# A change to a kernel

A Trainium2 kernel in Tile. Each change is traced through the code before it is run; then its result is given, and at the end why.

## The inputs

From the reference program:

~~~python
kernel_name = 'mk_seq_postln_d1_jaxref_r4_d1c03f'
~~~

The reference program's inputs, by name, type and shape:

~~~text
L0_attn_hidden_state: float32 [2, 1024, 512]
L0_attn_Wq: float32 [512, 512]
L0_attn_bq: float32 [512]
L0_attn_Wk: float32 [512, 128]
L0_attn_bk: float32 [128]
L0_attn_Wv: float32 [512, 128]
L0_attn_bv: float32 [128]
L0_attn_Wo: float32 [512, 512]
L0_attn_bo: float32 [512]
L0_ffn_gate_w: float32 [32, 512]
L0_ffn_w_gate_up: float32 [32, 512, 704]
L0_ffn_w_down: float32 [32, 352, 512]
L0_ffn_ws_gate_up: float32 [512, 1408]
L0_ffn_ws_down: float32 [704, 512]
~~~

## The kernel

This version passes the check below. Parts that the changes do not touch are left out, as marked.

~~~python
from collections import defaultdict
from contextlib import ExitStack
import concourse.bass as bass
import concourse.tile as tile
from concourse import mybir
from concourse.bass import ds, ts
from concourse.masks import make_identity, make_upper_triangular
from concourse._compat import with_exitstack
F32 = mybir.dt.float32
F32R = mybir.dt.float32r
F16 = mybir.dt.float16
BF16 = mybir.dt.bfloat16
I32 = mybir.dt.int32
U32 = mybir.dt.uint32
AF = mybir.ActivationFunctionType
ALU = mybir.AluOpType
# ... lines 17 to 23 stand in the diff
NT = T // P
KC = D // P
NH, NG, HD = 32, 8, 16
TB = 512
NBLK, BT = T // TB, TB // P
E, K, C, I = 32, 6, 96, 352
GR, EG, TG = 8, 4, 3
SH = 2 * I
NSF = 6
SCALE = 16.0
# ... lines 34 to 40 stand in the diff
    const = ctx.enter_context(tc.tile_pool(name="const", bufs=1))
    mem = ctx.enter_context(tc.tile_pool(name="mem", bufs=1))
    sp = ctx.enter_context(tc.tile_pool(name="sp", bufs=3))
    dram = ctx.enter_context(tc.tile_pool(name="dram", bufs=1, space=DRAM))
    psum = ctx.enter_context(tc.tile_pool(name="psum", bufs=1, space=PSUM))
    def s4(shape, dtype, name):
# ... lines 47 to 53 stand in the diff
    def dtile(name, shape, dtype=F32):
        return dram.tile(shape, dtype, tag=name, name=name)
    x1_d = dtile("x1_d", [NROW, XW])
    acc_d = dtile("acc_d", [NROW, D])
    x1T_d = [dtile(f"x1T_d{k}", [P, KC, TB]) for k in range(NBLK)]
    qd = [[dtile(f"qd{k}_{c}", [3, P, TB], BF16) for c in range(KC)] for k in range(NBLK)]
    kd = [dtile(f"kd{b}", [3, P, S], BF16) for b in range(NB)]
    od = [dtile(f"od{i}", [P, TB]) for i in range(4)]
    rd = [dtile(f"rd{i}", [4, TB]) for i in range(4)]
    wsrc = a["wqkv"].rearrange("(c p) n -> p c n", p=P)
    xsrc = a["xT"].rearrange("(c p) t -> p c t", p=P)
    def fetch_pairs(name, src):
        tiles = []
        for h in range(2):
            st = s4([P, 2, 512], F32, f"{name}{h}")
            nc.sync.dma_start(out=st, in_=src[:, ts(h, 2), :])
            tiles.append(st)
# ... lines 71 to 79 stand in the diff
    nc.sync.dma_start(out=bo_sb, in_=a["bo"].broadcast_to([P, D]))
    gw_sb = fixed_tile("gw_sb", [P, KC, E])
    nc.sync.dma_start(out=gw_sb, in_=a["gwT"].rearrange("(c p) e -> p c e", p=P))
    ident = fixed_tile("ident", [P, P])
    make_identity(nc, ident)
    identb = fixed_tile("identb", [P, P], BF16)
    nc.vector.tensor_copy(identb, ident)
    estack = fixed_tile("estack", [P, E])
    nc.vector.tensor_reduce(estack, ident.rearrange("p (c e) -> p e c", e=E), AX.X, ALU.add)
    eps = fixed_tile("eps", [P, 1])
    nc.gpsimd.memset(eps, EPS)
    mhalf = fixed_tile("mhalf", [P, 1])
    nc.gpsimd.memset(mhalf, -0.5)
    V = []
    for b in range(NB):
        V.append([s4([P, 4, NG, 32], F32, f"v{b}_{h}") for h in range(2)])
        for h in range(2):
            nc.gpsimd.memset(V[b][h], 1.0)
    kpair = [s4([99, 2, S], BF16, f"kst{i}") for i in range(2)]
# ... lines 99 to 102 left out
    def split(pair, src, how="av"):
        hi, lo = pair
        if how[0] == "a":
            nc.scalar.copy(hi, src)
        elif how[0] == "v":
            nc.vector.tensor_copy(hi, src)
        else:
            nc.gpsimd.tensor_scalar(hi, src, 1.0, 0.0, ALU.mult, ALU.add)
        (nc.vector if how[1] == "v" else nc.gpsimd).tensor_tensor(lo, src, hi.bitcast(F32), ALU.subtract)
    def pair(name, n=512, rows=P):
        t = (s4 if n > 256 else s2)([P, 2, n], F32R, name)
        return t[:rows, 0, :], t[:rows, 1, :]
    def products(ps, weights, data):
        n = len(weights)
        k = 0
        for (wh, wl), (dh, dl) in zip(weights, data):
            for l, r in ((wh, dh), (wl, dh), (wh, dl)):
                nc.tensor.matmul(ps, lhsT=l, rhs=r, start=(k == 0), stop=(k == 3 * n - 1))
                k += 1
                yield 1
    def cut(p, cols):
        return p[0][:, cols], p[1][:, cols]
    wkv = [pair(f"wkv{c}", 256) for c in range(KC)]
    wq = [pair(f"wq{c}") for c in range(KC)]
    xs = {}
    def split_x(k, how):
# ... lines 129 to 140 stand in the diff
        yield from products(ps, w, xs[k])
        bias = b_sb[:, m : m + 1]
        if m == 1:
            vT = s2([P, TB], F32, f"vT{k}")
            nc.scalar.activation(vT, ps, AF.Identity, bias=bias)
            yield -1
# ... lines 147 to 156 stand in the diff
        if fast:
            nc.scalar.activation(p3[:, 0, :], ps, AF.Identity, bias=bias)
            nc.vector.scalar_tensor_tensor(r, ps, bias, p3[:, 0, :], ALU.add, ALU.subtract)
        else:
            q = s2([P, TB], F32, f"q{k}_{m}")
            nc.scalar.activation(q, ps, AF.Identity, bias=bias)
            nc.gpsimd.tensor_scalar(p3[:, 0, :], q, 1.0, 0.0, ALU.mult, ALU.add)
            nc.gpsimd.tensor_tensor(r, q, p3[:, 0, :], ALU.subtract)
        nc.gpsimd.tensor_scalar(p3[:, 1, :], r, 1.0, 0.0, ALU.mult, ALU.add)
        nc.gpsimd.tensor_tensor(p3[:, 2, :], r, p3[:, 1, :], ALU.subtract)
        if not fast:
            yield -2
        dst = kd[k // 2][:, :, ts(k % 2, TB)] if m == 0 else qd[k][m - 2]
        nc.sync.dma_start(out=dst.rearrange("n p t -> p n t"), in_=p3)
    units = [(k, g) for k in range(NBLK) for g in range(NG)]
    NU = len(units)
    done = defaultdict(int)
    qst, maxima, o_ps, chunk, att, x1T, kept = {}, {}, {}, {}, {}, {}, {}
    def fetch_stacks(u):
        k, g = units[u]
        src = kd[k // 2][:, ds(g * HD, HD), :]
        for r0, n, p in ((0, 3, 0), (48, 2, 1), (80, 1, 2)):
            nc.sync.dma_start(
                out=kst(u)[r0 : r0 + n * HD, :], in_=src[p : p + 1].broadcast_to([n, HD, S])
            )
        q = s4([99, 4, TB], BF16, f"qst{u}")
        qst[u] = q
        src = qd[k][g // 2][:, ts(g % 2, 64), :]
        for r0, n in ((0, 3), (48, 2), (80, 1)):
            nc.sync.dma_start(
                out=q[r0 : r0 + n * HD, :, :].rearrange("r j t -> r (j t)"),
                in_=src[0:n].rearrange("n (d j) t -> n d (j t)", j=4),
            )
    def max_steps(u, i):
        if i == 0:
            maxima[u] = sp.tile([P, 4, BT, 2], F32, tag="mx", name=f"mx{u}")
        qt = i // 2
        for j in (2 * (i % 2), 2 * (i % 2) + 1):
            for h in range(2):
                ps = bank("mx", [P, 512], f"pm{u}_{i}_{j}_{h}")
                nc.tensor.matmul(
                    ps, lhsT=qst[u][0:96, j, ts(qt, P)], rhs=kst(u)[0:96, ts(h, 512)], start=True, stop=True
                )
                nc.vector.tensor_reduce(maxima[u][:, j, qt, h : h + 1], ps, AX.X, ALU.max)
                yield
    def max_place(u):
        neg = sp.tile([P, 16], F32, tag="neg", name=f"neg{u}")
        nc.vector.tensor_reduce(
            neg, maxima.pop(u).rearrange("p j q h -> p (j q) h"), AX.X, ALU.max, negate=True
        )
        n3 = sp.tile([P, 3, 16], BF16, tag="n3", name=f"n3_{u}")
        nc.gpsimd.tensor_scalar(n3[:, 0, :], neg, 1.0, 0.0, ALU.mult, ALU.add)
        r = sp.tile([P, 16], F32, tag="nr", name=f"nr{u}")
        nc.gpsimd.tensor_tensor(r, neg, n3[:, 0, :], ALU.subtract)
# ... lines 211 to 216 stand in the diff
        nc.scalar.copy(nT, pt)
        yield
        nc.sync.dma_start(out=qst[u][96:99, :, :].rearrange("n j (q t) -> n (j q) t", t=P), in_=nT)
    def scores(u, kt, j, es):
        ps = bank("sc", [P, 512], f"ps{u}_{kt}_{j}")
        nc.tensor.matmul(ps, lhsT=kst(u)[:, ts(kt, P)], rhs=qst[u][:, j, :], start=True, stop=True)
        if j % 2 == 0:
            es.append(s4([P, 2, 512], F32, f"e{u}_{kt}_{j}"))
        nc.scalar.activation(es[-1][:, j % 2, :], ps, AF.Exp, scale=1.0 / HD**0.5)
    def weigh(u, kt, es):
        k, g = units[u]
        if kt == 0:
            o_ps[u] = bank("o", [P, TB], f"po{u}")
        for j in range(4):
            nc.tensor.matmul(
                o_ps[u][32 * j : 32 * j + 32, :],
                lhsT=V[k // 2][kt // 4][:, kt % 4, g, :],
                rhs=es[j // 2][:, j % 2, :],
                start=(kt == 0),
                stop=(kt == 7),
            )
    def leave(u):
        k, g = units[u]
        c, s = g // 2, g % 2
        half = slice(64 * s, 64 * s + 64)
        o = s2([P, TB], F32, f"o{u}")
        nc.scalar.copy(o, o_ps.pop(u))
        yield
        o_d, r_d = od[u % 4], rd[u % 4]
        nc.sync.dma_start(out=o_d, in_=o)
        yield
        rows = o_d.rearrange("(j r) t -> j r t", r=32)
        den = sp.tile([P, 16], F32, tag="den", name=f"den{u}")
        nc.sync.dma_start(out=den, in_=rows[:, HD, :].rearrange("j (q t) -> j q t", t=16))
        if s == 0:
# ... lines 252 to 263 stand in the diff
            nc.gpsimd.tensor_tensor(t, un, rec, ALU.mult)
            split(att[k, c], t, "pp")
            del chunk[k, c]
# ... lines 267 to 308 stand in the diff
        while done["x1T", k] < BT:
            yield -1
        for h in range(2):
            nc.sync.dma_start(out=x1T_d[k][:, ts(h, 2), :], in_=x1T[k][h])
        ps = bank("m", [P, TB], f"pr{k}")
        for c in range(KC):
            nc.tensor.matmul(
                ps[32 * c : 32 * c + 32, :],
                lhsT=gw_sb[:, c, :],
                rhs=x1T[k][c // 2][:, c % 2, :],
                start=True,
                stop=True,
            )
# ... lines 322 to 327 stand in the diff
            yield 2
        nc.vector.tensor_copy(logits[:, ts(k, BT), :], pl)
        done["logits", k] = 1
    def integers(name, n, base=0, step=1, channel=0, dtype=F32):
        i = s2([P, n], I32, f"{name}_i")
        nc.gpsimd.iota(i, pattern=[[step, n]], base=base, channel_multiplier=channel)
        f = fixed_tile(name, [P, n], dtype)
        nc.gpsimd.tensor_copy(f, i)
        return f
    col_e = integers("col_e", E)
    col_c = integers("col_c", C, dtype=F16)
    tok1 = integers("tok1", NT, base=1, step=P, channel=1)
    spare_row = integers("spare_row", 1, base=T, channel=1)
    tri32 = s2([P, P], F32, "tri32")
    make_upper_triangular(nc, tri32, val=1.0, diag=False)
    tri = fixed_tile("tri", [P, P], BF16)
    nc.gpsimd.tensor_copy(tri, tri32)
    ones = fixed_tile("ones", [P, P], BF16)
    nc.gpsimd.memset(ones, 1.0)
    taken = fixed_tile("taken", [P, NT + 1, E], BF16)
    nc.gpsimd.memset(taken[:, 0, :], 0.0)
    ids = fixed_tile("ids", [C, E])
    nc.gpsimd.memset(ids, 0.0)
    rows = fixed_tile("rows", [C, E], I32)
    def choose(k):
        def small(name, shape, dtype=F32):
            return sp.tile([P] + shape, dtype, tag=name, bufs=1, name=f"{name}{k}")
        while not done["logits", k]:
            yield -1
        lg = logits[:, ts(k, BT), :]
# ... lines 358 to 365 left out
            nc.vector.max_index(gi[:, t, :], gv[:, t, :], gs[:, t, :])
        gif = small("gif", [BT, TG])
        nc.vector.tensor_copy(gif, gi[:, :, 0:TG])
        one_g = small("one_g", [BT, TG, GR])
        nc.vector.tensor_tensor(
            one_g.rearrange("p t k g -> p (t k) g"),
            col_e[:, :GR].unsqueeze(1).broadcast_to([P, BT * TG, GR]),
            gif.rearrange("p t k -> p (t k)").unsqueeze(2).broadcast_to([P, BT * TG, GR]),
            ALU.is_equal,
        )
        keep_g = small("keep_g", [BT, GR])
        nc.vector.tensor_reduce(keep_g, one_g.rearrange("p t k g -> p t g k"), AX.X, ALU.add)
        masked = small("masked", [BT, E])
        nc.vector.tensor_tensor(
            masked.rearrange("p t (g e) -> p (t g) e", e=EG),
            lg.rearrange("p t (g e) -> p (t g) e", e=EG),
            keep_g.rearrange("p t g -> p (t g)").unsqueeze(2).broadcast_to([P, BT * GR, EG]),
            ALU.mult,
        )
        nc.vector.tensor_scalar(masked, masked, 0.0, None, ALU.add)
        tv = small("tv", [BT, 8])
        ti = small("ti", [BT, 8], U32)
        for t in range(BT):
            nc.vector.max(tv[:, t, :], masked[:, t, :])
            nc.vector.max_index(ti[:, t, :], tv[:, t, :], masked[:, t, :])
        tif = small("tif", [BT, K])
        nc.vector.tensor_copy(tif, ti[:, :, 0:K])
# ... lines 393 to 404 stand in the diff
            tif.rearrange("p t k -> p (t k)").unsqueeze(2).broadcast_to([P, BT * K, E]),
            ALU.is_equal,
        )
        sel = small("sel", [BT, E], BF16)
        with nc.allow_low_precision("zeros and ones"):
            nc.vector.tensor_reduce(sel, hot.rearrange("p (t k) e -> p t e k", k=K), AX.X, ALU.add)
        for t in range(BT):
            n = BT * k + t
            nc.vector.tensor_tensor(taken[:, n + 1, :], taken[:, n, :], sel[:, t, :], ALU.add)
        what = small("what", [BT * K, E], F16)
        for t in range(BT):
            n = BT * k + t
            nc.gpsimd.tensor_tensor(
                what[:, ts(t, K), :],
                hot[:, ts(t, K), :],
                tok1[:, n : n + 1].unsqueeze(2).broadcast_to([P, K, E]),
                ALU.mult,
            )
        yield -6
        nc.sync.dma_start(
            out=x1_d[ts(k, TB), D:XW].rearrange("(t p) e -> p t e", p=P), in_=ex
        )
        ps = bank("m", [P, BT, E], f"pos{k}")
        flat = ps.rearrange("p t e -> p (t e)")
        nc.tensor.matmul(flat, lhsT=tri, rhs=sel.rearrange("p t e -> p (t e)"), start=True, stop=False)
        nc.tensor.matmul(
            flat,
            lhsT=ones,
            rhs=taken[:, ts(k, BT), :].rearrange("p t e -> p (t e)"),
            start=False,
            stop=True,
        )
        yield 1
        pos = small("pos", [BT, E])
        nc.vector.tensor_copy(pos, ps)
        for t in range(BT):
            nc.vector.tensor_tensor(
                hot[:, ts(t, K), :],
                hot[:, ts(t, K), :],
                pos[:, t : t + 1, :].broadcast_to([P, K, E]),
                ALU.mult,
            )
        slot = small("slot", [BT * K], F16)
# ... lines 448 to 459 stand in the diff
        yield -4
        ps = bank("m", [P, E], f"ids{k}")
        n = BT * K
# ... lines 463 to 469 stand in the diff
            )
            yield 0.25
        nc.vector.tensor_tensor(ids, ids, ps[:C, :], ALU.add)
        if k == NBLK - 1:
            none = small("none", [E])
            nc.vector.tensor_scalar(none[:C], ids, 0.0, None, ALU.is_equal)
            nc.vector.tensor_scalar(none[:C], none[:C], spare_row[:C], None, ALU.mult)
            nc.vector.tensor_tensor(ids, ids, none[:C], ALU.add)
            nc.vector.tensor_scalar(ids, ids, -1.0, None, ALU.add)
# ... lines 479 to 510 stand in the diff
        sg = s2([P, TB], F32, f"ss{k}_{n}")
        nc.scalar.activation(sg[sl, :], pg[0:m, :], AF.Silu)
        nc.vector.tensor_tensor(sg[sl, :], pu[sl, :], sg[sl, :], ALU.mult)
        h = tuple(x[sl, :] for x in pair(f"sh{k}_{n}"))
        split(h, sg[sl, :], "av")
        hs[k, n] = h
# ... lines 517 to 529 stand in the diff
        src = a["wgu"][e].rearrange("(c p) n -> p c n", p=P)
        w1[e] = []
        for i, n in enumerate((2 * P, 2 * P, 2 * IC[2])):
            t = s4([P, KC, n], F32, f"w1_{e}_{i}")
            nc.sync.dma_start(out=t, in_=src[:, :, ds(2 * P * i, n)])
            w1[e].append(t)
        ta, tb = s4([P, 2, D], F32, f"w2a_{e}"), s2([P, D], F32, f"w2b_{e}")
        nc.sync.dma_start(out=ta, in_=a["wdn"][e, 0 : 2 * P, :].rearrange("(c p) n -> p c n", p=P))
        nc.sync.dma_start(out=tb[: IC[2], :], in_=a["wdn"][e, 2 * P : I, :])
        w2[e] = [ta[:, 0, :], ta[:, 1, :], tb[: IC[2], :]]
    def expert_gather(e):
        xg[e] = s4([C, XW], F32, f"xg{e}")
        nc.gpsimd.indirect_dma_start(
            out=xg[e],
            out_offset=None,
            in_=x1_d[:, :],
            in_offset=bass.IndirectOffsetOnAxis(ap=rows[:, e : e + 1], axis=0),
        )
    def expert_turn(e):
        ps = bank("m", [P, KC, C], f"pt{e}")
        for c in range(KC):
# ... lines 551 to 565 stand in the diff
                    nc.tensor.matmul(ps[:m, n, :], lhsT=w, rhs=xgT[e][:, c, :], start=(c == 0), stop=(c == KC - 1))
        sg = s2([P, 3, C], F32, f"se{e}")
        t = s4([P, 2, 3, C], F32R, f"he{e}")
        for m, n in ((P, slice(0, 2)), (IC[2], slice(2, 3))):
            nc.scalar.activation(sg[:m, n, :], pg[:m, n, :], AF.Silu)
            nc.vector.tensor_tensor(sg[:m, n, :], pu[:m, n, :], sg[:m, n, :], ALU.mult)
            split((t[:m, 0, n, :], t[:m, 1, n, :]), sg[:m, n, :], "vv")
        he[e] = [(t[:m, 0, n, :], t[:m, 1, n, :]) for n, m in enumerate(IC)]
    def expert_down(e):
        ps = bank("mx", [P, D], f"py{e}")
        for _ in products(ps[:C, :], he.pop(e), w2.pop(e)):
            pass
        y = s2([C, D], F32, f"ye{e}")
        nc.scalar.activation(y, ps[:C, :], AF.Copy, scale=xg[e][:, D + e : D + e + 1])
        nc.gpsimd.indirect_dma_start(
            out=acc_d[:, :],
            out_offset=bass.IndirectOffsetOnAxis(ap=rows[:, e : e + 1], axis=0),
            in_=y,
# ... lines 584 to 592 stand in the diff
        fixed[it].append(gen)
# ... lines 594 to 631 stand in the diff
    def events(it):
# ... lines 633 to 650 stand in the diff
            u, kt = divmod(it, 8)
            um, im = divmod(it + LEAD, 8)
            if im == 0 and 0 < um <= NU:
                begin(it, max_place(um - 1))
                events(it)
            steps = max_steps(um, im) if um < NU else iter(())
            es = []
            for j in range(4):
                if on:
                    scores(u, kt, j, es)
                next(steps, None)
                if j == 1:
                    background(it, 2.5 if on else 7)
            next(steps, None)
# ... lines 665 to 740 stand in the diff
        return np.asarray(inputs[name])
    x = given("L0_attn_hidden_state").reshape(T, D)
    def queries(w):
        return w.reshape(-1, 4, 2, 4, HD).transpose(0, 1, 2, 4, 3).reshape(-1, D)
    wq, bq = queries(given("L0_attn_Wq")), queries(given("L0_attn_bq"))
    wsgu = given("L0_ffn_ws_gate_up")
    order = np.concatenate(
        [np.arange(n * P, min(n * P + P, SH)) + i * SH for n in range(NSF) for i in range(2)]
    )
    cols = np.concatenate([np.arange(0, 2 * P), I + np.arange(0, 2 * P), np.arange(2 * P, I), I + np.arange(2 * P, I)])
    arrays = {
        "x": x,
        "xT": x.T,
        "wqkv": np.concatenate([given("L0_attn_Wk"), given("L0_attn_Wv"), wq], axis=1),
        "bqkv": np.concatenate([given("L0_attn_bk"), given("L0_attn_bv"), bq[0]]).reshape(6, P).T,
        "wo": given("L0_attn_Wo"),
        "bo": given("L0_attn_bo").reshape(1, D),
# ... lines 758 to 761 left out
        "wsdn": given("L0_ffn_ws_down"),
    }
    return {f"in_{n}": np.ascontiguousarray(v) for n, v in arrays.items()}
def kernel(**inputs):
    import concourse.bacc as bacc
    from concourse.bass_utils import run_bass_kernel_spmd
# ... lines 768 to 773 left out
    args["out"] = nc.dram_tensor("out_0", (T, D), F32, kind="ExternalOutput").ap()
# ... lines 775 to 777 left out
    return r.results[0]["out_0"].reshape(NB, S, D)
~~~

## The check

Each version is built for the chip and then run in the instruction-level simulator with its race detector on. The run must end, and the outputs must be finite and agree with the reference within bounds. A version can fail by a data race, a semaphore race, a deadlock, NaN or inf, wrong values, a read of memory that it has not written, or a refusal by the build. The simulator fills memory that was never written with NaN and refuses most reads of bytes that still belong to an earlier tile. Tile gives a tile its slot at its first write; tiles of one tag take their slots in the order in which the code first writes them, while other ready work may be reordered; a deadlock over slots is found when the kernel is built. The race detector takes semaphore waits and drains, with what follows from them, as order. Queue order serves between TensorE's matmuls and transposes, except in the row-tile case below; on another engine it does not order a compute instruction's write after an earlier compute instruction's read, whatever the distance. It also counts as data races, when nothing orders them, two engines on one PSUM bank and 32-partition quadrant, reads included; two matmuls from different row tiles of one tiling mode into one bank and quadrant; and two Pool instructions in which different Q7 cores both read or both write the same 16 partitions, the cores being counted from each operand's start partition. A wait on an engine's compute instruction covers its earlier compute instructions. Most reads of SBUF or PSUM bytes last written under another tensor's name are refused, padding included.

## Change 1, to the kernel above

~~~diff
--- before.py
+++ after.py
@@ -17,7 +17,7 @@
 AX = mybir.AxisListType
 PSUM = bass.MemoryType.PSUM
 DRAM = bass.MemoryType.DRAM
-PE, SP = mybir.EngineType.PE, mybir.EngineType.SP
+ENGINES = {getattr(mybir.EngineType, n) for n in ("PE", "SP", "Activation", "DVE", "Pool")}
 P = 128
 NB, S, D = 2, 1024, 512
 T = NB * S
@@ -34,7 +34,8 @@
 EPS = 1e-5
 XW = D + E
 NROW = T + C
-LEAD = 13
+EL = 6
+LEAD = 12
 @with_exitstack
 def attention_moe_kernel(ctx: ExitStack, tc: tile.TileContext, a: dict):
     nc = tc.nc
@@ -47,7 +48,11 @@
         return mem.tile(shape, dtype, tag="s4", bufs=NS4, name=name)
     def s2(shape, dtype, name):
         return mem.tile(shape, dtype, tag="s2", bufs=NS2, name=name)
+    turns = []
     def bank(tag, shape, name, dtype=F32):
+        if tag == "m" and turns:
+            turns.append(turns.pop(0))
+            tag = turns[0]
         return psum.tile(shape, dtype, tag=tag, bufs={"sc": 3, "mx": 3, "o": 1, "m": 1}[tag], name=name)
     def fixed_tile(name, shape, dtype=F32):
         return const.tile(shape, dtype, tag=name, name=name)
@@ -71,9 +76,8 @@
         return [tiles[c // 2][:, c % 2, :] for c in range(KC)]
     st_kv = s4([P, KC, 2 * P], F32, "st_kv")
     nc.sync.dma_start(out=st_kv, in_=wsrc[:, :, 0 : 2 * P])
-    st_x = {0: fetch_pairs("st_x0", xsrc[:, :, 0:TB])}
+    st_x = {k: fetch_pairs(f"st_x{k}", xsrc[:, :, ts(k, TB)]) for k in range(2)}
     st_q = fetch_pairs("st_q", wsrc[:, :, 2 * P :])
-    st_x[1] = fetch_pairs("st_x1", xsrc[:, :, TB : 2 * TB])
     b_sb = fixed_tile("b_sb", [P, 6])
     nc.sync.dma_start(out=b_sb, in_=a["bqkv"])
     bo_sb = fixed_tile("bo_sb", [P, D])
@@ -129,12 +133,6 @@
         xs[k] = [pair(f"x{k}_{c}") for c in range(KC)]
         for c in range(KC):
             split(xs[k][c], st_x[k][c], how)
-    for c in range(KC):
-        split(wkv[c], st_kv[:, c, :])
-    split_x(0, "av")
-    for c in range(KC):
-        split(wq[c], st_q[c], "ap")
-    split_x(1, "av")
     def project_in(k, m, fast, tag="m"):
         w = [cut(wkv[c], ts(m, P)) if m < 2 else cut(wq[c], ts(m - 2, P)) for c in range(KC)]
         ps = bank(tag, [P, TB], f"pp{k}_{m}")
@@ -147,10 +145,10 @@
             pt = bank(tag, [P, BT, P], f"pvt{k}")
             for i in range(BT):
                 nc.tensor.transpose(pt[:, i, :], vT[:, ts(i, P)], ident)
+                yield 1
             nc.scalar.copy(
                 V[k // 2][k % 2][:, :, :, 0:HD], pt.rearrange("p i (g d) -> p i g d", d=HD)
             )
-            yield 4
             return
         p3 = s4([P, 3, TB], BF16, f"p3_{k}_{m}")
         r = s2([P, TB], F32, f"r{k}_{m}")
@@ -211,6 +209,7 @@
         nc.gpsimd.tensor_scalar(n3[:, 1, :], r, 1.0, 0.0, ALU.mult, ALU.add)
         nc.gpsimd.tensor_tensor(n3[:, 2, :], r, n3[:, 1, :], ALU.subtract)
         yield
+        yield
         pt = bank("mx", [48, P], f"pn{u}", BF16)
         nc.tensor.transpose(pt, n3.rearrange("p n c -> p (n c)"), identb)
         nT = sp.tile([48, P], BF16, tag="nT", name=f"nT{u}")
@@ -252,12 +251,13 @@
             chunk[k, c] = s2([P, TB], F32, f"un{k}_{c}"), s2([P, TB], F32, f"rec{k}_{c}")
         un, rec = chunk[k, c]
         nc.sync.dma_start(out=un[half, :], in_=rows[:, 0:HD, :])
+        yield
         rden = sp.tile([P, 16], F32, tag="rden", name=f"rden{u}")
         nc.vector.reciprocal(rden, den)
-        yield
         nc.sync.dma_start(out=r_d.rearrange("j (q t) -> (j q) t", t=16), in_=rden)
         yield
         nc.sync.dma_start(out=rec[half, :], in_=r_d.unsqueeze(1).broadcast_to([4, HD, TB]))
+        yield
         if s:
             att[k, c] = pair(f"at{k}_{c}")
             t = s2([P, TB], F32, f"t{k}_{c}")
@@ -267,42 +267,44 @@
     wo = []
     def load_wo():
         st = fetch_pairs("st_wo", a["wo"].rearrange("(c p) n -> p c n", p=P))
+        yield
+        yield
         for c in range(KC):
             wo.append(pair(f"wo{c}"))
             split(wo[c], st[c], "ap")
-    def norm_scale(var, name):
-        s = sp.tile([P, 2], F32, tag="ns", name=name)
-        nc.gpsimd.tensor_tensor(s[:, 1:2], var, eps, ALU.add)
-        nc.gpsimd.tensor_tensor(s[:, 0:1], s[:, 1:2], mhalf, ALU.pow)
-        return s[:, 0:1]
+            yield
     def stats(y, name):
         st = sp.tile([P, 6], F32, tag="st", name=f"st_{name}")
         nc.vector.bn_stats(st, y)
-        mv = sp.tile([P, 2], F32, tag="mv", name=f"mv_{name}")
+        mv = sp.tile([P, 2], F32, tag="mv", bufs=6, name=f"mv_{name}")
         nc.vector.bn_aggr(mv, st)
-        return mv[:, 0:1], norm_scale(mv[:, 1:2], f"ns_{name}")
+        s = sp.tile([P, 2], F32, tag="ns", bufs=6, name=f"ns_{name}")
+        nc.gpsimd.tensor_tensor(s[:, 1:2], mv[:, 1:2], eps, ALU.add)
+        nc.gpsimd.tensor_tensor(s[:, 0:1], s[:, 1:2], mhalf, ALU.pow)
+        return mv[:, 0:1], s[:, 0:1]
     def project_out(k, i):
         t = BT * k + i
         xr = s2([P, D], F32, f"xr{t}")
         nc.sync.dma_start(out=xr, in_=a["x"][ts(t, P), :])
+        yield -2
         nc.gpsimd.tensor_tensor(xr, xr, bo_sb, ALU.add)
-        yield -1
         ps = bank("m", [P, D], f"pj{t}")
         yield from products(ps, [cut(att[k, c], ts(i, P)) for c in range(KC)], wo)
         y = s2([P, D], F32, f"y{t}")
         nc.vector.tensor_tensor(y, ps, xr, ALU.add)
         mean, rstd = stats(y, f"a{t}")
+        yield -2
         nc.vector.tensor_scalar(y, y, mean, rstd, ALU.subtract, ALU.mult)
-        yield -3
+        yield -1
         nc.sync.dma_start(out=x1_d[ts(t, P), 0:D], in_=y)
         if i == 0:
             x1T[k] = [s4([P, 2, TB], F32, f"x1T{k}_{h}") for h in range(2)]
         ps = bank("m", [P, KC, P], f"px{t}")
         for c in range(KC):
             nc.tensor.transpose(ps[:, c, :], y[:, ts(c, P)], ident)
+            yield 1
         for h in range(2):
             nc.scalar.copy(x1T[k][h][:, :, ts(i, P)], ps[:, ts(h, 2), :])
-        yield 4
         done["x1T", k] += 1
     logits = fixed_tile("logits", [P, NT, E])
     def route(k):
@@ -322,6 +324,7 @@
         l4 = s2([P, TB], F32, f"l4_{k}")
         nc.scalar.copy(l4, ps)
         yield 4
+        yield -1
         pl = bank("m", [P, BT, E], f"pl{k}")
         for i in range(BT):
             nc.tensor.matmul(pl[:, i, :], lhsT=l4[:, ts(i, P)], rhs=estack, start=True, stop=True)
@@ -393,12 +396,13 @@
         ex = small("ex", [BT, E])
         nc.vector.tensor_tensor(ex, masked, tv[:, :, 0:1].broadcast_to([P, BT, E]), ALU.subtract)
         nc.scalar.activation(ex, ex, AF.Exp)
+        yield -1
         den = small("rt_den", [BT])
         nc.vector.tensor_reduce(den, ex, AX.X, ALU.add)
         nc.vector.reciprocal(den, den)
         nc.vector.tensor_scalar(den, den, SCALE, None, ALU.mult)
         nc.vector.tensor_tensor(ex, ex, den.unsqueeze(2).broadcast_to([P, BT, E]), ALU.mult)
-        hot = s4([P, BT * K, E], F32, f"hot{k}")
+        hot = s2([P, BT * K, E], F16, f"hot{k}")
         nc.vector.tensor_tensor(
             hot,
             col_e.unsqueeze(1).broadcast_to([P, BT * K, E]),
@@ -448,12 +452,12 @@
         with nc.allow_low_precision("integers up to 2048"):
             nc.vector.tensor_reduce(slot, hot, AX.X, ALU.add)
         where = []
-        for h in range(2):
-            w = s4([P, BT * K // 2, C], F16, f"where{k}_{h}")
+        for h in range(3):
+            w = s2([P, BT * K // 3, C], F16, f"where{k}_{h}")
             nc.vector.tensor_tensor(
                 w,
-                col_c.unsqueeze(1).broadcast_to([P, BT * K // 2, C]),
-                slot[:, ts(h, BT * K // 2)].unsqueeze(2).broadcast_to([P, BT * K // 2, C]),
+                col_c.unsqueeze(1).broadcast_to([P, BT * K // 3, C]),
+                slot[:, ts(h, BT * K // 3)].unsqueeze(2).broadcast_to([P, BT * K // 3, C]),
                 ALU.is_equal,
             )
             where.append(w)
@@ -463,7 +467,7 @@
         for j in range(n):
             nc.tensor.matmul(
                 ps[:C, :],
-                lhsT=where[2 * j // n][:, j % (n // 2), :],
+                lhsT=where[3 * j // n][:, j % (n // 3), :],
                 rhs=what[:, j, :],
                 start=(j == 0),
                 stop=(j == n - 1),
@@ -479,32 +483,35 @@
             nc.vector.tensor_copy(rows, ids)
     wsrc_gu = a["wsgu"].rearrange("(c p) n -> p c n", p=P)
     NF = SH * 2 // P
-    wsg, wsd, hs = {}, {}, {}
+    wsg, wsd, hs, staged = {}, {}, {}, {}
+    def shared_fetch(f):
+        staged[f] = s2([P, KC, P], F32, f"st_sg{f}")
+        nc.sync.dma_start(out=staged[f], in_=wsrc_gu[:, :, ts(f, P)])
     def shared_weights(f):
-        st = s2([P, KC, P], F32, f"st_sg{f}")
-        nc.sync.dma_start(out=st, in_=wsrc_gu[:, :, ts(f, P)])
         t = s4([P, 2, KC, P], F32R, f"wsg{f}")
-        split((t[:, 0], t[:, 1]), st, "av")
+        split((t[:, 0], t[:, 1]), staged.pop(f), "av")
         wsg[f] = [(t[:, 0, c, :], t[:, 1, c, :]) for c in range(KC)]
+    def chunk_rows(n):
+        return slice(0, P) if n < NSF - 1 else slice(64, P)
+    def shared_fetch_down(n):
+        r = chunk_rows(n)
+        staged["d", n] = s2([P, D], F32, f"st_sd{n}")
+        nc.sync.dma_start(out=staged["d", n][r, :], in_=a["wsdn"][ds(n * P, r.stop - r.start), :])
     def shared_weights_down(n):
-        m0, m = (0, P) if n < NSF - 1 else (64, 64)
-        st = s2([P, D], F32, f"st_sd{n}")
-        nc.sync.dma_start(out=st[m0 : m0 + m, :], in_=a["wsdn"][ds(n * P, m), :])
-        t = pair(f"wsd{n}")
-        t = tuple(x[m0 : m0 + m, :] for x in t)
-        split(t, st[m0 : m0 + m, :], "av")
+        r = chunk_rows(n)
+        t = tuple(x[r, :] for x in pair(f"wsd{n}"))
+        split(t, staged.pop(("d", n))[r, :], "av")
         wsd[n] = t
-    def shared_data(k):
+    def shared_fetch_data(k):
         st_x[k] = fetch_pairs(f"st_y{k}", x1T_d[k])
-        split_x(k, "av")
     def shared_up(k, n):
         if n < NSF - 1:
-            pg, pu = bank("sc", [P, TB], f"sg{k}_{n}"), bank("sc", [P, TB], f"su{k}_{n}")
+            pg, pu = bank("mx", [P, TB], f"sg{k}_{n}"), bank("mx", [P, TB], f"su{k}_{n}")
             yield from products(pg, wsg[2 * n], xs[k])
             yield from products(pu, wsg[2 * n + 1], xs[k])
             m0, m = 0, P
         else:
-            pg = pu = bank("sc", [P, TB], f"sg{k}_{n}")
+            pg = pu = bank("mx", [P, TB], f"sg{k}_{n}")
             yield from products(pg, wsg[2 * n], xs[k])
             m0, m = 64, 64
         sl = slice(m0, m0 + m)
@@ -517,13 +524,11 @@
     def shared_down(k, i):
         t = BT * k + i
         y = s2([P, D], F32, f"sy{t}")
-        nc.sync.dma_start(out=y, in_=x1_d[ts(t, P), 0:D])
-        ps = bank("mx", [P, D], f"sd{t}")
+        nc.gpsimd.dma_start(out=y, in_=x1_d[ts(t, P), 0:D])
+        ps = bank("sc", [P, D], f"sd{t}")
         yield from products(ps, [cut(hs[k, n], ts(i, P)) for n in range(NSF)], [wsd[n] for n in range(NSF)])
         nc.vector.tensor_tensor(y, ps, y, ALU.add)
-        kept["acc", t] = y
-    def shared_store(t):
-        nc.sync.dma_start(out=acc_d[ts(t, P), :], in_=kept.pop(("acc", t)))
+        nc.gpsimd.dma_start(out=acc_d[ts(t, P), :], in_=y)
     IC = (P, P, I - 2 * P)
     w1, w2, xg, xgT, he = {}, {}, {}, {}, {}
     def expert_load(e):
@@ -551,15 +556,18 @@
             nc.tensor.transpose(ps[:, c, :], xg[e][:, ts(c, P)], ident[:C, :C])
         xgT[e] = s2([P, KC, C], F32, f"xgT{e}")
         nc.scalar.copy(xgT[e], ps)
+    def expert_weights(e):
         w = []
         for n in range(3):
             p = tuple(x[: IC[n], :] for x in pair(f"w2s{e}_{n}"))
             split(p, w2[e][n], ("av", "av", "ap")[n])
             w.append(p)
         w2[e] = w
-    def expert_up(e):
+    def expert_up(e, between=None):
         pg, pu = bank("sc", [P, 3, C], f"pg{e}"), bank("sc", [P, 3, C], f"pu{e}")
         for ps, i in ((pg, 0), (pu, 1)):
+            if i and between:
+                between()
             for n, m in enumerate(IC):
                 for c in range(KC):
                     w = w1[e][i][:, c, ts(n, P)] if n < 2 else w1[e][2][:, c, ds(i * m, m)]
@@ -584,9 +592,6 @@
             in_offset=None,
             compute_op=ALU.add,
         )
-    def run(gen):
-        for _ in gen:
-            pass
     fixed = defaultdict(list)
     spare = []
     def begin(it, gen):
@@ -594,38 +599,56 @@
     def plain(f, *args):
         f(*args)
         yield
+    def more_x(k):
+        st_x[k] = fetch_pairs(f"st_x{k}", xsrc[:, :, ts(k, TB)])
+        yield
+        yield
+        xs[k] = []
+        for c in range(KC):
+            xs[k].append(pair(f"x{k}_{c}"))
+            split(xs[k][c], st_x[k][c], "ap")
+            if c % 2:
+                yield
+        done["x", k] = 1
+    def later(k, m):
+        while not done["x", k]:
+            yield -1
+        yield from project_in(k, m, False)
     for m in range(2, 6):
         spare.append([-LEAD, project_in(1, m, False)])
-    def more_x(k):
-        st_x[k] = fetch_pairs(f"st_x{k}", xsrc[:, :, ts(k, TB)])
-        yield
-        split_x(k, "ap")
     for k in (2, 3):
-        begin(4 + 3 * (k - 2), more_x(k))
-    for m, k in [(0, 2), (0, 3), (1, 2), (1, 3)] + [(m, k) for k in (2, 3) for m in range(2, 6)]:
-        spare.append([10, project_in(k, m, False)])
-    begin(70, plain(load_wo))
+        begin(-LEAD + 4 + 6 * (k - 2), more_x(k))
+    for m, k in [(0, 2), (1, 2), (0, 3), (1, 3)] + [(m, k) for k in (2, 3) for m in range(2, 6)]:
+        spare.append([-LEAD, later(k, m)])
+    begin(60, load_wo())
     for u in range(NU):
         k, g = units[u]
         begin(8 * u + 9, leave(u))
         if g == NG - 1:
             for i in range(BT):
-                spare.append([8 * u + 17 + i, project_out(k, i)])
+                spare.append([8 * u + 16 + i, project_out(k, i)])
             spare.append([8 * u + 24, route(k)])
         if u > 1:
             begin(8 * (u - 1) - LEAD - 1, plain(fetch_stacks, u))
-    debt, active = [0.0], []
+    debt, active, free = [0.0], [], [-99]
     def background(it, budget):
         debt[0] = min(debt[0] + budget, 4)
         while debt[0] > 0:
-            task = active.pop() if active else next((task for task in spare if task[0] <= it), None)
-            if task is None:
+            if active:
+                task = active.pop()
+            elif free[0] > it:
                 return
+            else:
+                task = next((task for task in spare if task[0] <= it), None)
+                if task is None:
+                    return
             n = next(task[1], None)
             if n is None:
                 spare.remove(task)
+                free[0] = it if turns else it + 1
             elif n < 0:
                 task[0] = it - n
+                free[0] = it if turns else it + 1
             else:
                 debt[0] -= n
                 active.append(task)
@@ -633,18 +656,79 @@
         for gen in fixed.pop(it, []):
             if next(gen, "end") != "end":
                 fixed[it + 1].append(gen)
-    zero = s2([P, D + E], F32, "zero") if False else s4([C, XW], F32, "zero")
+    zero = s4([C, XW], F32, "zero")
     nc.gpsimd.memset(zero, 0.0)
-    with tc.manual_schedule(engines={PE, SP}):
+    def run(gen):
+        for _ in gen:
+            pass
+    def stream():
+        shared_fetch_data(0)
+        for f in range(4):
+            shared_fetch(f)
+        yield
+        yield
+        yield
+        split_x(0, "av")
+        for f in range(2):
+            shared_weights(f)
+        yield
+        for f in range(2, 4):
+            shared_weights(f)
+        yield
+        loaded = 0
+        for k in range(NBLK + 1):
+            for n in range(NSF):
+                if k == 0:
+                    for f in range(2 * n + 4, min(2 * n + 6, NF)):
+                        shared_fetch(f)
+                    if n == NSF - 1:
+                        for i in range(3):
+                            shared_fetch_down(i)
+                if k < NBLK:
+                    yield from shared_up(k, n)
+                if k == 0:
+                    for f in range(2 * n + 4, min(2 * n + 6, NF)):
+                        shared_weights(f)
+                if k == 1 and n < 2:
+                    for i in range(3 * n, 3 * n + 3):
+                        shared_weights_down(i)
+                    if n == 0:
+                        for i in range(3, 6):
+                            shared_fetch_down(i)
+                if k + 1 < NBLK:
+                    if n == 3:
+                        while not done["logits", k + 1]:
+                            yield
+                        shared_fetch_data(k + 1)
+                    if n == 4:
+                        split_x(k + 1, "av")
+                if k == NBLK - 1:
+                    while loaded < (0, 1, 2, 3, 4, 6)[n]:
+                        expert_load(loaded)
+                        loaded += 1
+                if k and n >= 2:
+                    yield from shared_down(k - 1, n - 2)
+    with tc.manual_schedule(engines=ENGINES):
         nc.sync.dma_start(out=x1_d[T:NROW, :], in_=zero)
         nc.sync.dma_start(out=acc_d[T:NROW, :], in_=zero[:, 0:D])
-        for n, (k, m) in enumerate([(0, 0), (1, 0), (0, 2), (0, 1), (1, 1), (0, 3), (0, 4), (0, 5)]):
-            run(project_in(k, m, True, "sc"))
-            if n == 2:
-                fetch_stacks(0)
-                fetch_stacks(1)
+        for c in range(KC):
+            split(wkv[c], st_kv[:, c, :])
+        split_x(0, "av")
+        run(project_in(0, 0, True, "sc"))
+        run(project_in(0, 1, True, "sc"))
+        split_x(1, "av")
+        run(project_in(1, 0, True, "sc"))
+        for c in range(KC):
+            split(wq[c], st_q[c], "ap")
+        run(project_in(0, 2, True, "sc"))
+        fetch_stacks(0)
+        fetch_stacks(1)
+        run(project_in(1, 1, True, "sc"))
+        for m in range(3, 6):
+            run(project_in(0, m, True, "sc"))
         before = None
         last = 8 * NU
+        shared = stream()
         for it in range(-LEAD, last + 2):
             events(it)
             on = 0 <= it < last
@@ -665,76 +749,61 @@
             if before is not None:
                 weigh(*before)
             before = (u, kt, es) if on else None
-        stream = []
-        pre = {}
-        for k in range(NBLK + 1):
-            for n in range(NSF):
-                if k < NBLK:
-                    stream.append(("up", k, n))
-                if k and n >= 2:
-                    stream.append(("down", k - 1, n - 2))
-        it = last + 1
+            if um >= NU:
+                next(shared)
+        turns.extend("mo")
         for k in range(NBLK):
-            spare.append([it + 12 + 9 * k, choose(k)])
-        shared_data(0)
-        for f in range(4):
-            shared_weights(f)
-        loaded = 0
-        for what, k, n in stream:
-            if what == "up" and k == 0:
-                for f in range(2 * n + 4, min(2 * n + 6, NF)):
-                    shared_weights(f)
-            if what == "up" and k == 0 and n >= 3:
-                shared_weights_down(2 * n - 6)
-                shared_weights_down(2 * n - 5)
-            if what == "up" and n == 4 and k + 1 < NBLK:
-                while k + 1 == NBLK - 1 and not done["logits", k + 1]:
+            spare.append([it + 14 + 5 * k, choose(k)])
+        count = 0
+        for _ in shared:
+            count += 1
+            if count % 6 == 0:
+                if count % 12 == 0:
+                    it += 1
                     events(it)
-                    background(it, 4)
-                    it += 1
-                shared_data(k + 1)
-            if what == "up" and k == NBLK - 1 and n % 2 == 1:
-                expert_load(loaded)
-                loaded += 1
-            work = shared_up(k, n) if what == "up" else shared_down(k, n)
-            count = 0
-            for _ in work:
-                count += 1
-                if count % 6 == 0:
-                    if count % 12 == 0:
-                        it += 1
-                        events(it)
-                    background(it, 4)
-            if what == "down":
-                begin(it + 1, plain(shared_store, BT * k + n))
+                background(it, 4)
         while fixed or spare:
             it += 1
             events(it)
             background(it, 4)
         for e in range(3):
             expert_gather(e)
+        expert_weights(0)
         expert_turn(0)
         for e in range(E):
+            if e + EL < E:
+                expert_load(e + EL)
             if e + 3 < E:
-                expert_load(e + 3)
                 expert_gather(e + 3)
-            expert_up(e)
             if e + 1 < E:
+                expert_weights(e + 1)
+            if e == E - 1:
+                expert_up(e, lambda: expert_down(e - 1))
+            else:
+                expert_up(e)
                 expert_turn(e + 1)
-            if e:
-                expert_down(e - 1)
+                if e:
+                    expert_down(e - 1)
         expert_down(E - 1)
+        ys = []
         for t in range(0, NT, 2):
             y = s4([P, 2, D], F32, f"ly{t}")
             nc.sync.dma_start(out=y, in_=acc_d[ts(t // 2, 2 * P), :].rearrange("(t p) n -> p t n", p=P))
-            kept["y", t] = y
-        for t in range(0, NT, 2):
-            y = kept["y", t]
-            for i in range(2):
-                mean, rstd = stats(y[:, i, :], f"l{t + i}")
-                nc.vector.tensor_scalar(y[:, i, :], y[:, i, :], mean, rstd, ALU.subtract, ALU.mult)
-            nc.sync.dma_start(out=a["out"][ts(t // 2, 2 * P), :].rearrange("(t p) n -> p t n", p=P), in_=y)
-NS4, NS2 = 38, 20
+            ys.append(y)
+        known = []
+        for t in range(NT + 2):
+            if t < NT:
+                known.append(stats(ys[t // 2][:, t % 2, :], f"l{t}"))
+            if t >= 2:
+                y, (mean, rstd) = ys[t // 2 - 1], known[t - 2]
+                shift = sp.tile([P, 1], F32, tag="sh", name=f"sh{t}")
+                nc.vector.scalar_tensor_tensor(shift, mean, -1.0, rstd, ALU.mult, ALU.mult)
+                nc.scalar.activation(y[:, t % 2, :], y[:, t % 2, :], AF.Identity, bias=shift, scale=rstd)
+                if t % 2:
+                    nc.sync.dma_start(
+                        out=a["out"][ts(t // 2 - 1, 2 * P), :].rearrange("(t p) n -> p t n", p=P), in_=y
+                    )
+NS4, NS2 = 39, 18
 def layout(inputs):
     import numpy as np
     def given(name):
~~~

### Trace

1. The hunks in order.
 - `ENGINES` replaces `PE, SP`: all five engines follow code order.
 - `EL = 6`; `LEAD` 13 to 12.
 - `bank` alternates "m" and "o" once `turns` is filled.
 - Prologue loads and splits move.
 - Yields are added in `project_in`, `max_place`, `leave`, `load_wo`, `project_out`, `route` and `choose`.
 - `stats`: "mv" and "ns" get six buffers.
 - `hot` becomes F16 in s2; `where` becomes three s2 tiles.
 - Shared weights are split into fetch and use; `shared_up` moves to "mx", `shared_down` to "sc", with Pool DMAs.
 - `expert_weights` and `between` are new; `later`, `free` and `stream` are new; the final norm moves to ScalarE; NS4 39, NS2 18.

2. Space. 39·4096 + 18·2048 = 196608 bytes; the old 38·4096 + 20·2048 is also 196608. Six more small "mv"/"ns" slots and three "sh" slots add a few hundred bytes at most. `hot` is 24·32·2 = 1536 bytes and `where` 8·96·2 = 1536, both inside 2048.

3. Does `max_place` still finish in time? It begins at 8·um − 12. Its steps fall at +0, +1, +2 (transpose), +3 (DMA into rows 96:99). Scores of unit um−1 start at 8·um − 8, which is +4. The DMA is written first in code, by one iteration.

4. `fetch_stacks(u)` runs at 8u − 21, and scores of unit u−2 run to 8u − 9. Two `kpair` tiles of [99, 2, S] hold four stacks; the `kst` lines are left out. With four, unit u−4 ended at 8u − 25. The old fetch was one iteration earlier, so this distance grew.

5. Are the projections written before they are fetched? `fetch_stacks(16)` is at 107. Twelve tasks for k = 2, 3 cost about 12 matmuls at 2.5 per iteration plus gaps from `free`, near 6 each, starting near 9: about 82 with the V transposes. k = 1 queries finish soon after 0 and are needed at 43. `more_x` sets `done["x", k]`, which `later` tests. The order holds.

6. `leave(7)` starts at 65; six steps end at 70 with `att`, and `project_out(0, 0)` may start at 72. `load_wo` starts at 60 and ends by 66. `leave(31)` runs 257 to 262, against 264. Its first step empties the "o" bank at 257, before `turns.extend("mo")`.

7. PSUM in the stream. `shared_up` holds two of three "mx" banks; the stream's first `next` is at it 244 and its first matmul several steps later, while the last `pn31` transpose falls at 246. `shared_down` uses "sc" one at a time. Background tasks take "m"/"o" in turn, and each reads its bank before a negative yield.

8. s4 slots in the stream, at k, n = 4, with every weight in place: wsg 11, wsd 6, xs[k] 4, hs[k−1] 6, hs[k] 5, staging 2 make 34; xs[k+1] takes it to 38. At k = 3, wsg falls by two per n. At n = 5: wsd 6, hs 12, experts 16 make 34, and loads 4 and 5 want 8 more, 42 against 39. Can the SP load wait for ever? The next releases are hs[2], read by the matmuls of `shared_down(2, 3)`; TensorE needs neither the loads nor `y` for them. The load resumes.

9. s4 slots for experts, e = 1 after load(7) and gather(4): w1 of 1..7 is 21, w2a of 2..7 is 6, xg 0..4 is 5, he 1, w2s 6: exactly 39. `expert_weights(2)` then wants three more before code reaches `expert_up(1)`. That looks like a cycle. But its splits are on ScalarE, VectorE and Pool, whereas the matmuls of `expert_up(1)` are on TensorE and need only w1, xgT and "sc" banks. They free three w1 slots, exactly the three wanted. Then w2a frees one for he(1), and `expert_down(0)` frees more. Later trips that still load an expert have the same count.

10. Last expert: `between` runs `expert_down(30)` between gate and up, on an "mx" bank with he(30) ready; `expert_down(31)` follows. Every expert goes down once.

11. `choose` tiles have `bufs=1`, starts are now 5 apart, and all engines are ordered. From 257: choose(0) at 271, 272, 278, 282; choose(1) at 276, 277, 283, 287. At 277 sel(1) on VectorE waits for the TensorE read of sel(0) at 278, and what(1) on Pool waits for the ids(0) matmuls at 282. Does a cycle close?

12. sel(1): TensorE has about 12 stream matmuls between 277 and 278. A third "mx" bank and the ScalarE release of `pg` let it go on without VectorE, so pos(0) is reached. ex(1) waits only for an SP DMA.

13. what(1): Pool stops until 282, so a following `y` load stops, and the VectorE add of `shared_down` with it. The ids(0) matmuls need `where(0)` from VectorE at 278. A `shared_down` takes 18 yields, an iteration only 12, so a `y` load after what(1) has its add after `where(0)`. From a stuck add TensorE can run about 12 + 18 + 24 matmuls before needing VectorE, against at most about 50 to ids(0). Its "m"/"o" bank was read at or before 278. The same distances serve choose(2) and choose(3). No cycle appears, though the margin depends on yield counts.

14. Values. `hot` holds one-hots or positions up to 2048, exact in F16. `where[3 * j // n]` with n = 24 and `j % 8` cover 0..23 once. The ending computes rstd·y − mean·rstd, the old formula; indices t//2 − 1 and t%2 match t−2. The `[P,1]` scale and bias are legal on ScalarE. Three stats pairs are live, of six. `chunk_rows(5)` gives rows 64:128 for both the fetch and the split.

15. The Pool-queue DMAs of x1_d and acc_d in `shared_down` are plain F32 copies. By the Trainium skill's page "DMA: Bandwidth & Descriptors", only the completion semaphore orders dependent DMAs; Tile emits those waits by tensor, and the scatters and final loads name the same `acc_d`.

16. No certain fault was found. The riskiest access is the single-buffer what(1) write, closed by `where(0)` preceding any stuck add; next is the exact 39-slot expert phase, closed by TensorE's independent release of w1. The forecast is a pass, with a slot deadlock as the main remaining risk.

Verdict before the run: it passes the check (chance of passing: 71 in 100).

### Result

The version deadlocked.

~~~text
DeadlockException: Deadlock detected!
Tile ex1_10715 (needed by I-10716, InstTensorTensor from kernel.py::397) is waiting for a slot of tag 'ex' of pool 'sp' (bufs=1); all of that tag's slots are held by ex0_10630.
If the tiles on a line above must be live at the same time, raise bufs= for their tag or give some of them another tag.
  line 844, in kernel: with tile.TileContext(nc) as tc:
~~~

## Trying a fix

On VectorE, I-10716 writes `ex1_10715` in `choose(1)`; the single `ex` slot belongs to `ex0_10630`. Its last reader, the store into `x1_d`, follows `yield -6`, so it is written at 278 or later. Starts at `it + 14 + 5 * k` put the `ex1` write at 276, and pending projections can delay `choose(0)` further. All engines follow code order, so VectorE stops there. `what(1)` on Pool then waits for VectorE's `hot(1)`, and later `y` loads queue behind it; likely the store into `x1_d` waits for such a load, which closes the cycle. `sel` and `what` have the same early reuse: their matmuls come after the next block's writes. A repair must put every reader before the next `choose` writes. Larger starting gaps would still drift; a completion flag would not.

~~~diff
--- before.py
+++ after.py
@@ -356,5 +356,5 @@
         def small(name, shape, dtype=F32):
             return sp.tile([P] + shape, dtype, tag=name, bufs=1, name=f"{name}{k}")
-        while not done["logits", k]:
+        while not done["logits", k] or (k > 0 and not done["ids", k - 1]):
             yield -1
         lg = logits[:, ts(k, BT), :]
@@ -475,4 +475,5 @@
             yield 0.25
         nc.vector.tensor_tensor(ids, ids, ps[:C, :], ALU.add)
+        done["ids", k] = 1
         if k == NBLK - 1:
             none = small("none", [E])
~~~

The flag is set after the `ids` matmuls and their add, so the `ex` store and the readers of `sel`, `what`, `pos` and `slot` precede the next block's writes in code. No buffer is added and no formula changes. The blocks now end later, near iteration 318, where `hot` and `where` share 18 s2 slots with six `w2b` tiles; about 15 are counted. The hidden risk is the exact 39-slot expert phase, which this run never reached. Chance of passing: 70 in 100.

The patched version passed the check.

The pass confirms that finishing one `choose` before the next cures the fault for the check; the patched version was not run on a chip. It orders more than needed and gives up all overlap between blocks. "must put every reader before" is too strong: in the earlier kernel `what(1)` nominally preceded the `ids(0)` matmuls and passed. The Pool link through `x1_d` was a guess, which no run tested.

## Why change 1 failed

The full slot and the late store are as the try says; the way the cycle closes is likelier another, read from the code. When `choose(1)` stops VectorE at 276, the stream is 15 matmuls into `shared_up(1, 3)`. That unit's `nc.vector.tensor_tensor(sg[sl, :], ...)` comes later, and `split(h, ...)` needs it to write `hs[1, 3]`.

`shared_fetch_data(2)`, nine matmuls further on, takes s4 slots after that tile, so its SP DMA cannot start. The store of `ex0`, later in code, stands behind it on SP. No Pool load is needed for this cycle.

The rule is the check's own: one tag's tiles are first written in code order. The earlier kernel spaced starts nine apart, with the store six after the start, and fixed only PE and SP.

On a chip. The build stops while the instructions are being ordered, so no program exists and nothing reaches a chip.

The trace in hindsight. Step 12 is where it went wrong: "ex(1) waits only for an SP DMA." It assumed that DMA could issue whenever needed. Step 11 had the starts and pauses that put `ex1` before the store of `ex0`, but tested only `sel` and `what` for a cycle. SP was never listed between those iterations. Counting stream yields puts `shared_fetch_data(2)` there. Step 11's times for `choose(0)` are also too early: the `project_out(3, i)` tasks stand before it in `spare` and still use the background budget at 271, so `choose(0)` starts, and the store of `ex0` comes, some iterations later.

Step 12's claim that TensorE can go on does not help, since the release needed is on SP. Step 13's "No cycle appears" is false for the same reason: its matmul counts followed TensorE, Pool and VectorE.

Step 16 named a slot deadlock as the main remaining risk, but placed it at `what(1)` and in the 39-slot expert phase. The first build stopped at `ex`. The patched version, whose expert phase is unchanged, passed, so that phase does not deadlock there; `what(1)` now follows the `ids(0)` matmuls in code, so its risk was removed rather than tested.

To carry over. When a change fixes the order of more engines or moves interleaved tasks closer, compare, for each tag, a tile's first write with the last read of the tile whose slot it needs, in code order. If the write comes first, list everything queued before that last read on its own engine, including DMAs that wait for slots of another tag, and see whether any of it needs work that stands behind the write.
